# A change to a kernel

A Trainium2 kernel in raw Bass. Each change is traced through the code before it is run; then its result is given, and at the end why.

## The inputs

From the reference program:

~~~python
kernel_name = 'mk_adj_preln_d4_adj_r2_a3d23a'
~~~

The reference program's inputs, by name, type and shape:

~~~text
x: float32 [1354, 256]
adj: float32 [1354, 1354]
L0_gnn_W_sa: float32 [256, 256]
L0_gnn_a_sa: float32 [1, 512]
L0_gnn_W_gcnb: float32 [256, 256]
L0_gnn_b_gcnb: float32 [256]
L0_gnn_Wa: float32 [1, 512]
L0_gnn_ba: float32 [1]
L0_gnn_Wb: float32 [1, 512]
L0_gnn_bb: float32 [1]
L1_gnn_W: float32 [4, 64, 64]
L1_gnn_V: float32 [4, 2, 64, 1]
L1_gnn_enc_bn_gamma: float32 [256]
L1_gnn_enc_bn_beta: float32 [256]
L1_gnn_enc_mlp_W: float32 [256, 256]
L1_gnn_enc_mlp_b: float32 [256]
L1_gnn_enc_mlp_bn_gamma: float32 [256]
L1_gnn_enc_mlp_bn_beta: float32 [256]
L1_gnn_dec_mlp_W: float32 [256, 256]
L1_gnn_dec_mlp_b: float32 [256]
L1_gnn_dec_mlp_bn_gamma: float32 [256]
L1_gnn_dec_mlp_bn_beta: float32 [256]
L2_gnn_W: float32 [256, 256]
L2_gnn_b: float32 [256]
L3_gnn_weight: float32 [256, 256]
L3_gnn_bias: float32 [256]
~~~

## The kernel

This version passes the check below. Parts that the changes do not touch are left out, as marked.

~~~python
from contextlib import ExitStack
import concourse.bass as bass
from concourse import mybir
F32 = mybir.dt.float32
F16 = mybir.dt.float16
ALU = mybir.AluOpType
ACT = mybir.ActivationFunctionType
AX_X = mybir.AxisListType.X
ds = bass.ds
P = 128
LN_EPS = 1e-5
BN_EPS = 1e-6
L0_EPS = 1e-5
ADJ_EPS = 1e-8
NORM_EPS = 1e-8
def gnn_stack(nc, x_in, adj_t, weights, blocks, cols, rows, out):
    N = out.shape[0]
    D = out.shape[1]
    T = -(-N // P)
    NP = T * P
    W = adj_t.shape[1]
    NC = 3
    C = W // NC
    LAST = N - (T - 1) * P
    F = D // P
    H = 4
    DH = D // H
    RING = 4
    assert F == 2 and C * NC == W and C <= 512 and W >= N
    (W_SA, W_SA_T, MLP_E, MLP_D, W_L2, W_L3) = range(6)
    (W_BD, W_BD_T) = range(2)
    (E_G, E_B, EM_B, EM_G, EM_BB, DM_B, DM_G, DM_BB) = range(8)
    R_GCNB, R_L2B, R_L3B, R_BA = 0, D, 2 * D, 3 * D
    NR = 3 * D + 2
    with ExitStack() as ctx:
        def sb(name, width, dt=F32):
            return ctx.enter_context(nc.sbuf_tensor("sb_" + name, [P, width], dt))
        def sem(name):
            return ctx.enter_context(nc.semaphore(name))
# ... lines 40 to 58 left out
        DG = D + 2
# ... lines 60 to 90 left out
        ps = ctx.enter_context(nc.psum_tensor("ps", [P, 8, 512], F32))
# ... lines 92 to 97 left out
        TR = -(-T // 2)
        NCONST = 11
        spill = nc.dram_tensor("spill", [2 * T * P, W], F32, kind="Internal").ap()
        def fm(a, width=NP):
            return a[:, :].rearrange("p (f n) -> p f n", f=F)
        def chunks(a, f=0, width=NP):
            return a[:, f * width:f * width + W].rearrange("p (c n) -> p c n", c=NC)
# ... lines 105 to 129 left out
        tile_arg, tile_tanh, tile_exp, tile_masked, tile_used, tile_summed = (
            sem("tile_arg"), sem("tile_tanh"), sem("tile_exp"), sem("tile_masked"), sem("tile_used"), sem("tile_summed"))
# ... lines 132 to 148 left out
        X_CUTS = (0, 4, 8, T)
        CD = 4
# ... lines 151 to 153 left out
        HALVES = ((0, CD), (CD, T))
# ... lines 155 to 159 left out
        num_copied, elu_relu, elu_exp, aff_act, aff_dve, ncol_ready = (
            sem("num_copied"), sem("elu_relu"), sem("elu_exp"), sem("aff_act"), sem("aff_dve"), sem("ncol_ready"))
        MISC = ([("frow", hd, c) for hd in range(H) for c in range(NC)]
                + [(k, pr, c) for pr in range(2) for k, n in (("sums", 2), ("spread", NC)) for c in range(n)])
        ER = -(-T // 4)
        SR = DH + 1
        ST = 512 // SR
        N0, NE, ND, N3 = T, H * T, 2 * T, T
        B0, BE, BD, B3 = 0, N0, N0 + NE, N0 + NE + ND
        def node_block(a, f, q):
            return a[:, :].rearrange("p (t d) -> p t d", d=D)[:, 4 * q:min(4 * q + 4, T), f * P:(f + 1) * P]
        def bank_block(bank, q):
            k = min(4, T - 4 * q)
            return ps[:, bank, 0:k * P].rearrange("p (t d) -> p t d", d=P)
        def by_node(dst, bank, k):
            for c0, c1_, nu in ((0, ER - 1, 4), (ER - 1, ER, T - 4 * (ER - 1))):
                yield (dst[:, 4 * c0:4 * (c1_ - 1) + nu].rearrange("p (c u) -> p c u", u=nu),
                       ps[:, bank, 0:4 * 96].rearrange("p (u c r) -> p c u r", u=4, c=3)[:, c0:c1_, 0:nu, k])
        block = ctx.enter_context(nc.Block())
        @block.sync
        def _(sp):
            for k in range(3):
                a, b = X_CUTS[k], X_CUTS[k + 1]
                sp.dma_start(x[:, a * D:b * D].rearrange("p (t d) -> p t d", d=D),
                             x_in[a * P:b * P, :].rearrange("(t p) d -> p t d", p=P)).then_inc(x_ld[k], 16)
            def load_w(dst, src, s):
                sp.dma_start(dst.rearrange("p (f n) -> p f n", f=F),
                             src.rearrange("(f p) n -> p f n", p=P)).then_inc(s, 16)
            load_w(a2, cols["a2"], w0_loaded)
            load_w(wt[:, W_SA_T * F * D:(W_SA_T + 1) * F * D], weights[W_SA_T], w0_loaded)
# ... lines 190 to 238 left out
        def _(pool):
            own = [0]
            def link(ins):
                own[0] += 1
                ins.then_inc(pool_own, 1)
                pool.wait_ge(pool_own, own[0])
            link(pool.memset(ident[:, :], 0.0))
            link(pool.memset(epsv[:, :], ADJ_EPS))
            pool.affine_select(out=ident[:, :], in_=ident[:, :], compare_op=ALU.not_equal, fill=1.0, base=0,
                               pattern=[[-1, P]], channel_multiplier=1).then_inc(consts, 1)
            pool.affine_select(out=epsv[:, T - 1:T], in_=epsv[:, T - 1:T], compare_op=ALU.is_ge, fill=0.0,
                               base=LAST - 1, pattern=[[0, 1]], channel_multiplier=-1).then_inc(consts, 1)
            pool.memset(ones[:, :], 1.0).then_inc(consts, 1)
            pool.memset(ones16[:, :], 1.0).then_inc(consts, 1)
# ... lines 253 to 259 left out
            def norm_power(layer):
                for k, (a, b) in enumerate(HALVES):
                    pool.wait_ge(lnvar, 2 * layer + k + 1)
                    link(pool.tensor_tensor(rstd[:, a:b], lnt[:, 4 * T + a:4 * T + b], mhalf[:, a:b], ALU.pow))
                    pool.tensor_tensor(nmr[:, a:b], lnt[:, 5 * T + a:5 * T + b], rstd[:, a:b], ALU.mult)\
                        .then_inc(lnpow, 1)
            def batch_power(k, blocks_=range(F)):
                for f in blocks_:
                    pool.wait_ge(bn_var, F * k + f + 1)
                    pool.tensor_tensor(bnv[:, f:f + 1], bnv[:, f:f + 1], mhalf[:, 0:1], ALU.pow).then_inc(bn_pow, 1)
            def node_values(j, base):
                pool.wait_ge(tile_used, base + j - 1)
                pool.tensor_copy(vs[:, ds((j % 2) * D, D)], h[:, ds(j * D, D)]).then_inc(vs_ready, 1)
            def sum_weights(j, base, before):
                pool.wait_ge(tile_masked, base + j + 1)
                pool.wait_ge(tile_summed, before + j)
                pool.tensor_tensor(s_acc[:, 0:W], s_acc[:, 0:W], ring[:, ds(((base + j) % RING) * W, W)],
                                   ALU.add).then_inc(tile_summed, 1)
            norm_power(0)
# ... lines 279 to 281 left out
            def sum_adjacency(j):
                pool.tensor_tensor(d_acc[:, 0:W], d_acc[:, 0:W], at[:, ds(j * W, W)],
                                   ALU.add).then_inc(tile_summed, 1)
                pool.wait_ge(tile_summed, j + 1)
# ... lines 286 to 308 left out
            def pair_values(pr, j):
                pool.tensor_copy(vs[:, ds(((pr * T + j) % 2) * P, P)],
                                 h[:, ds(j * D + pr * P, P)]).then_inc(vs_ready, 1)
# ... lines 312 to 337 left out
        def _(act):
            act.preload_act_table(ACT.Exp)
            act.wait_ge(consts, NCONST)
            def norm_apply(layer, halves=(0, 1), split=False):
                for k in halves:
                    a, b = HALVES[k]
                    act.wait_ge(lnpow, 2 * layer + k + 1)
                    for t in range(a, b):
                        act.activation(h[:, t * D:(t + 1) * D], x[:, t * D:(t + 1) * D], ACT.Relu,
                                       bias=nmr[:, t:t + 1], scale=rstd[:, t:t + 1]).then_inc(h_done, 1)
                    if split:
                        act.wait_ge(h_done, T * layer + b)
                        act.activation(h_hi[:, a * D:b * D], h[:, a * D:b * D], ACT.Copy).then_inc(h16_hi, 1)
            def copy_aggregate(done, count, dst):
                act.wait_ge(done, count)
                act.activation(chunks(dst), ps[:, 0:NC, 0:C], ACT.Copy).then_inc(agg_copied, 1)
# ... lines 354 to 361 left out
            def score_exp(j):
                act.wait_ge(tile_arg, j + 1)
                act.wait_ge(r3_copied, 8)
                act.activation(ring[:, ds((j % RING) * W, W)], tt[:, ds((j % 2) * W, W)], ACT.Exp,
                               bias=srt[:, ds(j, 1)], scale=-1.0).then_inc(tile_exp, 1)
# ... lines 367 to 385 left out
            norm_apply(1)
            def tanh(base, m, head_of, node_of):
                act.activation(tt[:, ds((m % 3) * W, W)], frow[:, ds(head_of(m) * W, W)], ACT.Tanh,
                               bias=f2[:, ds(head_of(m) * T + node_of(m), 1)], scale=0.5).then_inc(tile_tanh, 1)
            def exp(base, m):
                act.wait_ge(tile_tanh, base - BE + m + 1)
                act.wait_ge(tile_used, base + m - RING + 1)
                act.wait_ge(ring_saved, BE + NE if base == BD else base + m - RING + 1)
                act.wait_ge(f2_copied, 2 * H)
                act.activation(ring[:, ds(((base + m) % RING) * W, W)], tt[:, ds((m % 3) * W, W)], ACT.Exp,
                               scale=0.5).then_inc(tile_exp, 1)
            def tiles(base, a, b, head_of, node_of):
                with act.Fori(a, b) as m:
                    act.wait_ge(tile_exp, base + m - 1)
                    if base == BE:
                        act.wait_ge(frow_ready, NC * ((m + 1) // T) + NC)
                    act.wait_ge(f2_copied, 2 * H)
                    tanh(base, m + 1, head_of, node_of)
                    exp(base, m)
            def batch_affine(k, dst, src):
                act.wait_ge(bn_cols, F * k + 1)
                act.activation(chunks(dst), src, ACT.Identity, bias=bnv[:, 2 * F:2 * F + 1],
                               scale=bnv[:, F:F + 1]).then_inc(aff_act, 1)
            def elu_exp_part(n, f, nbias, ready, count):
                e = frow[:, 2 * f * W:(2 * f + 1) * W]
                act.wait_ge(ready, count)
                act.activation(e.rearrange("p (c n) -> p c n", c=NC), ps[:, f * NC:(f + 1) * NC, 0:C], ACT.Relu,
                               bias=nbias, scale=-1.0).then_inc(elu_relu, 1)
                act.wait_ge(elu_relu, n + 1)
                act.activation(e, e, ACT.Exp, scale=-1.0).then_inc(elu_exp, 1)
# ... lines 416 to 436 left out
            SPLIT = T + 6
# ... lines 438 to 468 left out
        def _(dve):
            own = [0]
            def link(ins):
                own[0] += 1
                ins.then_inc(dve_own, 1)
                dve.wait_ge(dve_own, own[0])
            def note(ins):
                own[0] += 1
                ins.then_inc(dve_own, 1)
            def row_stats(t):
                dve.bn_stats(stats[:, ds(t * 6, 6)], x[:, ds(t * D, D)]).then_inc(stats_done, 1)
            def norm_half(layer, half):
                a, b = HALVES[half]
                dve.wait_ge(stats_done, T * layer + b)
                s = stats[:, :].rearrange("p (t k) -> p k t", k=6)[:, :, a:b]
                total, diff, m2, d2, var, nmean = (lnt[:, k * T + a:k * T + b] for k in range(6))
                note(dve.tensor_tensor(total, s[:, 1], s[:, 4], ALU.add))
                note(dve.tensor_tensor(diff, s[:, 1], s[:, 4], ALU.subtract))
                link(dve.tensor_tensor(m2, s[:, 2], s[:, 5], ALU.add))
                note(dve.tensor_tensor(d2, diff, diff, ALU.mult))
                note(dve.tensor_scalar(nmean, total, -0.5, None, ALU.mult))
                link(dve.tensor_scalar(m2, m2, 1.0 / D, LN_EPS, ALU.mult, ALU.add))
                dve.scalar_tensor_tensor(var, d2, 0.25, m2, ALU.mult, ALU.add).then_inc(lnvar, 1)
            def round_stats(layer, r):
                for t in range(2 * r, min(2 * r + 2, T)):
                    row_stats(t)
                    for half, (a, b) in enumerate(HALVES):
                        if t == b - 1:
                            norm_half(layer, half)
            def copy_transposes(batch, dst):
                for r in range(TR):
                    dve.wait_ge(tr_done, batch * TR + r + 1)
                    k = min(2, T - 2 * r) * P
                    dve.tensor_copy(fm(dst)[:, :, 2 * r * P:2 * r * P + k],
                                    ps[:, 6 + r % 2, 0:F * 2 * P].rearrange("p (f n) -> p f n", f=F)[:, :, 0:k])\
                       .then_inc(tr_copied, 1)
            def copy_aggregate(done, count, dst):
                dve.wait_ge(done, count)
                dve.tensor_copy(chunks(dst, 1), ps[:, NC:2 * NC, 0:C]).then_inc(agg_copied, 1)
            def copy_rows(n, bank):
                dve.wait_ge(rows_mm, n)
                for a, b, w in ((0, 32 * (ER - 1), 512), (32 * (ER - 1), 96, NP - 512 * (ER - 1))):
                    dve.tensor_copy(row_buf[a:b, 0:w], ps[a:b, bank, 0:w]).then_inc(rows_copied, 1)
            def on_diagonal(values, done):
                for j in range(T):
                    d = at[:, j * W + j * P:j * W + min((j + 1) * P, W)]
                    dve.scalar_tensor_tensor(d, ident[:, 0:d.shape[1]], values[:, j:j + 1], d, ALU.mult,
                                             ALU.add).then_inc(done, 1)
# ... lines 517 to 522 left out
            def cast(j):
                dve.wait_ge(adj_ld[j], 16)
                dve.tensor_copy(at[:, j * W:(j + 1) * W], landing[j]).then_inc(cast_dve, 1)
            def low_parts(layer):
                for k, (a, b) in enumerate(HALVES):
                    dve.wait_ge(h16_hi, 2 * layer + k + 1)
                    dve.tensor_tensor(h_lo[:, a * D:b * D], h[:, a * D:b * D], h_hi[:, a * D:b * D],
                                      ALU.subtract).then_inc(h16_done, 1)
# ... lines 531 to 560 left out
            def score_arg(j):
                dve.scalar_tensor_tensor(tt[:, ds((j % 2) * W, W)], frow[:, 0:W], sr99[:, ds(j, 1)],
                                         frow[:, W:2 * W], ALU.add, ALU.max).then_inc(tile_arg, 1)
            def mask(n, j):
                dve.wait_ge(tile_exp, n + 1)
                w = ring[:, ds((n % RING) * W, W)]
                dve.tensor_tensor(w, w, at[:, ds(j * W, W)], ALU.mult).then_inc(tile_masked, 1)
# ... lines 568 to 594 left out
            def l0_mix(r):
                dve.wait_ge(np_mm, r + 1)
                for u in range(min(2, T - 2 * r)):
                    t = 2 * r + u
                    dve.scalar_tensor_tensor(e_pair[r % 2][:, u * D:(u + 1) * D], ps[:, r % 4, u * D:(u + 1) * D],
                                             ca[:, t:t + 1], xb[:, t * D:(t + 1) * D], ALU.mult, ALU.add)\
                       .then_inc(np_mixed, 1)
            def degrees():
                link(dve.tensor_scalar(dmax, ps[:, 7, 384:384 + T], 1.0, None, ALU.max))
                link(dve.reciprocal(dinv, dmax))
                note(dve.tensor_scalar(deg1, dmax, 1.0, None, ALU.add))
                link(dve.tensor_scalar(ndeg1, dmax, -1.0, -1.0, ALU.mult, ALU.add))
                dve.sem_inc(dinv_ready, 1)
# ... lines 608 to 639 left out
            def misc(*name):
                u = MISC.index(name)
                dve.wait_ge(misc_mm, u + 1)
                return 6 + u % 2
            def copy_frow(hd):
                for c in range(NC):
                    b = misc("frow", hd, c)
                    a = hd * W + c * C
                    dve.tensor_copy(frow[:, a:a + C], ps[:, b, 0:C]).then_inc(frow_ready, 1)
                    dve.wait_ge(frow_ready, NC * hd + c + 1)
                    dve.sem_inc(misc_read, 1)
# ... lines 651 to 656 left out
            def masks(first, j0, j1):
                with dve.Fori(j0, j1) as j:
                    mask(first + j, j)
            def copy_head(hd):
                b, pr = hd % 2, hd // 2
                mine, other = b * DH, (1 - b) * DH
                banks = ps[:, b * NC:(b + 1) * NC, 0:C]
                dve.wait_ge(tile_used, BE + (hd + 1) * T)
                dve.tensor_scalar(chunks(rinv, pr)[mine:mine + DH], banks[other:other + DH], 0.25, None,
                                  ALU.max).then_inc(head_copied, 1)
                if hd < H - 1:
                    dve.tensor_copy(chunks(ga, pr)[mine:mine + DH], banks[mine:mine + DH]).then_inc(head_copied, 1)
            def invert(pr):
                for k in range(2):
                    b = misc("sums", pr, k)
                    n = min(ST, T - k * ST)
                    link(dve.reciprocal(rcol[:, 2 * k * ST:2 * (k * ST + n)].rearrange("p (t s) -> p t s", s=2),
                                        ps[:, b, 0:n * SR].rearrange("p (t r) -> p t r", r=SR)[:, :, 0:SR:DH]))
                    dve.sem_inc(misc_read, 1)
                dve.tensor_copy(rbc.rearrange("p (k d) -> p k d", d=DH),
                                rcol[:, :].unsqueeze(2).to_broadcast([P, 2 * T, DH])).then_inc(rbc_ready, 1)
            def normalise(pr, chunks_=range(NC)):
                for c in chunks_:
                    b = misc("spread", pr, c)
                    w = min(4 * P, W - c * 4 * P)
                    a = pr * NP + c * 4 * P
                    note(dve.tensor_copy(rinv[:, a:a + w], ps[:, b, 0:w]))
                    dve.tensor_tensor(ga[:, a:a + w], ga[:, a:a + w], ps[:, b, 0:w], ALU.mult)\
                       .then_inc(norm_ready, 1)
                    dve.wait_ge(norm_ready, NC * pr + c + 1)
                    dve.sem_inc(misc_read, 1)
            for hd in range(H):
# ... lines 689 to 694 left out
                if hd == 2:
                    masks(first, 3, T - 1)
                    invert(0)
                    masks(first, T - 1, T)
                elif hd == 3:
                    masks(first, 3, 6)
                    normalise(0, range(2))
                    masks(first, 6, T - 1)
                    normalise(0, range(2, NC))
                    masks(first, T - 1, T)
                else:
                    masks(first, 3, T)
            def batch_stats(k, f, src, gamma, beta):
                for c in range(NC):
                    last = dve.bn_stats(bnst[:, (f * NC + c) * 6:(f * NC + c + 1) * 6], src(c, min(C, N - c * C)))
                    (link if c == NC - 1 else note)(last)
                link(dve.bn_aggr(bnag[:, f * 2:(f + 1) * 2], bnst[:, f * NC * 6:(f + 1) * NC * 6]))
                mean, var = bnag[:, 2 * f:2 * f + 1], bnag[:, 2 * f + 1:2 * f + 2]
                rs_, a, b = (bnv[:, i * F + f:i * F + f + 1] for i in range(3))
                dve.tensor_scalar(rs_, var, BN_EPS, None, ALU.add).then_inc(bn_var, 1)
                dve.wait_ge(bn_pow, F * k + f + 1)
                link(dve.tensor_tensor(a, rs_, col(gamma, f), ALU.mult))
                link(dve.tensor_tensor(b, mean, a, ALU.mult))
                dve.tensor_tensor(b, col(beta, f), b, ALU.subtract).then_inc(bn_cols, 1)
            def batch_affine(k, dst, src):
                dve.wait_ge(bn_cols, F * k + 2)
                dve.tensor_scalar(chunks(dst, 1), src, bnv[:, F + 1:F + 2], bnv[:, 2 * F + 1:2 * F + 2],
                                  ALU.mult, ALU.add).then_inc(aff_dve, 1)
            def elu(n, f, which, residual, dst, done):
                e = frow[:, 2 * f * W:(2 * f + 1) * W].rearrange("p (c n) -> p c n", c=NC)
                v = ps[:, f * NC:(f + 1) * NC, 0:C]
                dve.wait_ge(elu_exp, n + 1)
                if residual is None:
                    dve.scalar_tensor_tensor(chunks(dst, f), e, -1.0, v, ALU.add, ALU.max).then_inc(done, 1)
                    return
                link(dve.scalar_tensor_tensor(chunks(dst, f), e, ncol[:, (2 * which + 1) * F + f:(2 * which + 1) * F + f + 1],
                                              v, ALU.add, ALU.max))
                dve.scalar_tensor_tensor(dst[:, f * NP:f * NP + W], dst[:, f * NP:f * NP + W],
                                         col((EM_B, DM_B)[which], f), residual[:, f * NP:f * NP + W],
                                         ALU.add, ALU.add).then_inc(done, 1)
            def col(i, f):
                return colv[:, f * 8 + i:f * 8 + i + 1]
            def in_ga(f):
                return lambda c, n: ga[:, f * NP + c * C:f * NP + c * C + n]
            def projected_stats(f):
                dve.wait_ge(proj_mm, f + 1)
                batch_stats(0, f, lambda c, n: ps[:, f * NC + c, 0:n], E_G, E_B)
            projected_stats(0)
            copy_head(H - 1)
            invert(1)
            dve.wait_ge(num_copied, 1)
            normalise(1)
            projected_stats(1)
            batch_affine(0, gb, ps[:, NC:2 * NC, 0:C])
            masks(BD, 0, 3)
            dve.wait_ge(aff_dve, 1)
            dve.wait_ge(aff_act, 1)
            for f in range(F):
                elu(f, f, 0, gb, ga, mlp_sum)
                dve.wait_ge(mlp_sum, f + 1)
                batch_stats(1, f, in_ga(f), EM_G, EM_BB)
            batch_affine(1, ht, chunks(ga, 1))
            def average(q):
                dve.wait_ge(tile_used, BD + T * (q + 1))
                dve.tensor_tensor(chunks(ga, q), ps[:, q * NC:(q + 1) * NC, 0:C], chunks(rinv, q),
                                  ALU.mult).then_inc(norm_dec, 1)
            masks(BD, 3, T)
            for q in range(ER):
                dve.wait_ge(emb_mm, ER + q + 1)
                dve.tensor_copy(node_block(h, 1, q), bank_block(6 + (ER + q) % 2, q)).then_inc(emb_dve, 1)
            masks(BD + T, 0, 3)
            average(0)
            masks(BD + T, 3, 7)
            elu(F, 0, 0, None, gb, dec_ready)
            masks(BD + T, 7, T)
            dve.wait_ge(tile_masked, BD + ND)
            on_diagonal(deg1, diag_added)
            average(1)
            elu(F + 1, 1, 0, None, gb, dec_ready)
            dve.wait_ge(dec_ready, F)
            for f in range(F):
                elu(2 * F + f, f, 1, gb, ga, mlp_sum)
                dve.wait_ge(mlp_sum, F + f + 1)
                batch_stats(2, f, in_ga(f), DM_G, DM_BB)
            batch_affine(2, ht, chunks(ga, 1))
            for r in range(TR):
                dve.wait_ge(tr_done, 2 * TR + r + 1)
                a, b = 2 * r * D, min(2 * r + 2, T) * D
                dve.tensor_tensor(x[:, a:b], x[:, a:b], ps[:, 6 + r % 2, 0:b - a], ALU.add).then_inc(tr_copied, 1)
                if r:
                    dve.wait_ge(tr_copied, 2 * TR + r)
                    round_stats(2, r - 1)
            dve.wait_ge(tr_copied, 3 * TR)
            round_stats(2, TR - 1)
            low_parts(1)
            copy_aggregate(agg_done, 2, ga)
            def l2_scale(r):
                dve.wait_ge(np_mm, TR + r + 1)
                for u in range(min(2, T - 2 * r)):
                    dve.scalar_tensor_tensor(e_pair[r % 2][:, u * D:(u + 1) * D], ps[:, r % 4, u * D:(u + 1) * D],
                                             dinv[:, 2 * r + u:2 * r + u + 1], rowv[:, R_L2B:R_L2B + D], ALU.mult,
                                             ALU.add).then_inc(np_mixed, 1)
            l2_scale(0)
            for r in range(TR):
                if r:
                    dve.wait_ge(np_done, TR + r)
                if r + 1 < TR:
                    l2_scale(r + 1)
                if r:
                    round_stats(3, r - 1)
                a, k = 2 * r * D, min(2, T - 2 * r) * D
                dve.wait_ge(np_mixed, T + min(2 * r + 2, T))
                dve.scalar_tensor_tensor(x[:, a:a + k], e_pair[r % 2][:, 0:k], 0.0, x[:, a:a + k], ALU.max,
                                         ALU.add).then_inc(np_done, 1)
            dve.wait_ge(np_done, 2 * TR)
            round_stats(3, TR - 1)
            copy_transposes(3, ht)
            def square_norms(a, b):
                for t in range(a, b):
                    dve.wait_ge(hn_copied, t + 1)
                    note(dve.scalar_tensor_tensor(gb[:, t * D:(t + 1) * D], h[:, t * D:(t + 1) * D], 1.0,
                                                  h[:, t * D:(t + 1) * D], ALU.mult, ALU.mult,
                                                  accum_out=n2[:, t:t + 1]))
            def norm_floor(half):
                a, b = HALVES[half]
                dve.wait_ge(dve_own, own[0])
                dve.tensor_scalar(n2[:, a:b], n2[:, a:b], NORM_EPS * NORM_EPS, None, ALU.max).then_inc(nrm_done, 1)
            def unit_rows(half):
                dve.wait_ge(nrm_pow, half + 1)
                for t in range(*HALVES[half]):
                    dve.tensor_scalar(ga[:, t * D:(t + 1) * D], h[:, t * D:(t + 1) * D], nsum[:, t:t + 1], None,
                                      ALU.mult).then_inc(hn_done, 1)
            square_norms(*HALVES[0])
            norm_floor(0)
            square_norms(HALVES[1][0], HALVES[1][0] + 3)
            unit_rows(0)
            square_norms(HALVES[1][0] + 3, T)
            norm_floor(1)
            for r in range(TR):
                if r == 2:
                    unit_rows(1)
                dve.wait_ge(hi_done, r + 1)
                k = min(2, T - 2 * r)
                hi = fm(h_hi)[:, :, 2 * r * P:(2 * r + k) * P]
                dve.tensor_tensor(fm(h_lo)[:, :, 2 * r * P:(2 * r + k) * P],
                                  ps[:, 6 + r % 2, 0:F * 2 * P].rearrange("p (f n) -> p f n", f=F)[:, :, 0:k * P],
                                  hi, ALU.subtract).then_inc(tr_copied, 1)
            dve.wait_ge(agg_done, 2)
            dve.wait_ge(diag_added, T)
            on_diagonal(ndeg1, diag_removed)
            dve.wait_ge(diag_removed, T)
            with dve.Fori(0, T) as j:
                dve.wait_ge(sim_exp, NC * j + NC)
                w = ring[:, ds(((B3 + j) % RING) * W, W)]
                dve.scalar_tensor_tensor(w, at[:, ds(j * W, W)], epsv[:, ds(j, 1)], w, ALU.add, ALU.mult)\
                   .then_inc(tile_masked, 1)
            dve.tensor_tensor(x[:, :].rearrange("p (t d) -> p t d", d=D), x[:, :].rearrange("p (t d) -> p t d", d=D),
                              rowv[:, R_L3B:R_L3B + D].unsqueeze(1).to_broadcast([P, T, D]), ALU.add)\
               .then_inc(bias_done, 1)
            copy_rows(4, 6)
            dve.wait_ge(cols_mm, 4)
            for d, v in by_node(rs, 7, 0):
                link(dve.tensor_scalar(d, v, 1e-30, None, ALU.max))
            link(dve.reciprocal(rs, rs))
            copy_aggregate(tile_used, B3 + T, ga)
            dve.wait_ge(bias_done, 1)
            for t in range(T):
                dve.wait_ge(tr_done, 5 * TR + t // 2 + 1)
                a = (t % 2) * D
                last = dve.scalar_tensor_tensor(x[:, t * D:(t + 1) * D], ps[:, 6 + (t // 2) % 2, a:a + D],
                                                rs[:, t:t + 1], x[:, t * D:(t + 1) * D], ALU.mult, ALU.add)
                last.then_inc(np_done, 1)
        @block.tensor
        def _(pe):
            pe.wait_ge(consts, NCONST)
            def weight(i, f):
                return wt[:, (i * F + f) * D:(i * F + f + 1) * D]
            def to_feature_major(batch, src, ready, base, every=1):
                for r in range(TR):
                    pe.wait_ge(ready, base + min(2 * r + 2, T))
                    if r >= 2:
                        pe.wait_ge(tr_copied, batch * TR + r - 1)
                    for f in range(F):
                        for u in range(min(2, T - 2 * r)):
                            a = (2 * r + u) * D + f * P
                            last = pe.transpose(ps[:, 6 + r % 2, f * 2 * P + u * P:f * 2 * P + (u + 1) * P],
                                                src[:, a:a + P], ident[:, :])
                    last.then_inc(tr_done, 1)
            def to_node_major(batch, src):
                for r in range(TR):
                    if r >= 2:
                        if batch == 5:
                            pe.wait_ge(np_done, 2 * TR + 2 * (r - 1))
                        else:
                            pe.wait_ge(tr_copied, batch * TR + r - 1)
                    for u in range(min(2, T - 2 * r)):
                        for f in range(F):
                            a = f * NP + (2 * r + u) * P
                            last = pe.transpose(ps[:, 6 + r % 2, u * D + f * P:u * D + (f + 1) * P],
                                                src[:, a:a + P], ident[:, :])
                    last.then_inc(tr_done, 1)
            def node_product(dst, src, t, rhs, n):
                for f in range(F):
                    last = pe.matmul(dst, src[:, f * NP + t * P:f * NP + (t + 1) * P], rhs(f)[:, 0:n],
                                     start=f == 0, stop=f == F - 1)
                return last
            def keep_clock(n, bank):
                with pe.Fori(0, n):
                    for _ in range(4):
                        pe.matmul(ps[:, bank, 384:512], ident[:, :], ident[:, :], start=True, stop=True)
            def node_rows(bank, src, values):
                for f, v in enumerate(values):
                    for c in range(ER):
                        w = min(512, NP - 512 * c)
                        last = pe.matmul(ps[32 * c:32 * c + 32, bank, 0:w], v,
                                         src[:, f * NP + 512 * c:f * NP + 512 * c + w], start=f == 0,
                                         stop=f == len(values) - 1)
                last.then_inc(rows_mm, 1)
            def node_columns(n, bank):
                pe.wait_ge(rows_copied, 2 * n)
                for u in range(4):
                    k = 32 * len(range(u, T, 4))
                    last = pe.transpose(ps[:, bank, u * 96:u * 96 + k], row_buf[0:k, u * P:(u + 1) * P],
                                        ident[0:k, 0:k])
                last.then_inc(cols_mm, 1)
            def aggregate(k):
                def tile(j, start, stop):
                    for f in range(F):
                        for part in (h_hi, h_lo):
                            for c in range(NC):
                                last = pe.matmul(ps[:, f * NC + c, 0:C], part[:, ds(j * D + f * P, P)],
                                                 at[:, ds(j * W + c * C, C)], start=start and part is h_hi,
                                                 stop=stop and part is h_lo)
                    return last
                pe.wait_ge(h16_done, k + 1)
                tile(0, True, False)
                with pe.Fori(1, CD) as j:
                    tile(j, False, False)
                pe.wait_ge(h16_done, k + 2)
                with pe.Fori(CD, T - 1) as j:
                    if k == 0:
                        pe.wait_ge(cast_act, j - CD + 1)
                        pe.wait_ge(cast_dve, CD)
                    tile(j, False, False)
                if k == 0:
                    pe.wait_ge(cast_act, T - CD)
                tile(T - 1, False, True).then_inc(agg_done, 1)
            def weighted(base, vbase):
                def tile(j, slot, start, stop):
                    pe.wait_ge(vs_ready, vbase + j + 1)
                    pe.wait_ge(tile_masked, base + j + 1)
                    for f in range(F):
                        for c in range(NC):
                            last = pe.matmul(ps[:, f * NC + c, 0:C], vs[:, slot * D + f * P:slot * D + (f + 1) * P],
                                             ring[:, ds(((base + j) % RING) * W + c * C, C)], start=start, stop=stop)
                    last.then_inc(tile_used, 1)
                return tile
            pe.wait_ge(w0_loaded, 16 * NW0)
            for d in range(F):
                for f in range(F):
                    last = pe.matmul(ps[:, 0, d * 2:d * 2 + 2], weight(W_SA_T, f)[:, d * P:(d + 1) * P],
                                     a2[:, f * 2:f * 2 + 2], start=f == 0, stop=f == F - 1)
            last.then_inc(c0_mm, 1)
            to_feature_major(0, h, h_done, 0)
            pe.wait_ge(c0_copied, 1)
            pe.wait_ge(tr_copied, TR)
            node_rows(7, ht, [r3[:, f * 32:(f + 1) * 32] for f in range(F)])
            pe.wait_ge(cb_ready, F)
            for c in range(NC):
                for f in range(F):
                    last = pe.matmul(ps[:, 2 + c, 0:C], cb[:, f * P:(f + 1) * P],
                                     ht[:, f * NP + c * C:f * NP + (c + 1) * C], start=f == 0, stop=f == F - 1)
            last.then_inc(srow_mm, 1)
            node_columns(1, 6)
            pe.wait_ge(cast_dve, CD)
            pe.wait_ge(srow_copied, 1)
            aggregate(0)
            pe.wait_ge(agg_copied, 2)
            pe.wait_ge(wl0_loaded, 16 * NWL0)
            pe.wait_ge(r3_copied, 8)
            for t in range(T):
                if t >= 2:
                    pe.wait_ge(xb_added, 2 * (t - 1))
                node_product(ps[:, 6 + t % 2, 0:DG], ga, t, lambda f: wg[:, f * DG:(f + 1) * DG], DG)\
                    .then_inc(xb_mm, 1)
            tile = weighted(B0, 0)
            tile(0, 0, True, False)
            with pe.Fori(1, T - 2, 2) as j:
                tile(j, 1, False, False)
                tile(j + 1, 0, False, False)
            tile(T - 2, 1, False, False)
            pe.wait_ge(tile_summed, 2 * T)
            pe.wait_ge(xb_added, 2 * T)
            node_rows(6, s_acc, [ones[:, 0:32]])
            for t in range(T):
                pe.matmul(ps[:, 7, 384 + t:385 + t], d_acc[:, t * P:(t + 1) * P], ones16[:, 0:1], start=True, stop=True)
            tile(T - 1, 0, False, True)
            node_columns(2, 7)
            def node_products(src, i, read_before):
                for r in range(TR):
                    if r >= 4:
                        pe.wait_ge(np_mixed, read_before + 2 * (r - 3))
                    for u in range(min(2, T - 2 * r)):
                        last = node_product(ps[:, r % 4, u * D:(u + 1) * D], src, 2 * r + u, lambda f: weight(i, f), D)
                    last.then_inc(np_mm, 1)
            pe.wait_ge(agg_copied, 4)
            node_products(gb, W_SA, 0)
            pe.wait_ge(w_loaded, 16 * NWR)
            pe.wait_ge(np_mixed, T)
            for pr in range(F):
                last = pe.matmul(ps[:, 0, pr * 8:pr * 8 + 8], wbd[:, (W_BD_T * F + pr) * P:(W_BD_T * F + pr + 1) * P],
                                 vb[:, pr * 8:(pr + 1) * 8], start=True, stop=True)
            last.then_inc(c1_mm, 1)
            pe.wait_ge(dinv_ready, 1)
            to_feature_major(1, h, h_done, T)
            pe.wait_ge(cb_ready, F + H)
            pe.wait_ge(tr_copied, 2 * TR)
            def misc(*name):
                u = MISC.index(name)
                if u >= 2:
                    pe.wait_ge(misc_read, u - 1)
                return 6 + u % 2
            def make_frow(hd):
                pr = hd // 2
                for c in range(NC):
                    b = misc("frow", hd, c)
                    pe.matmul(ps[:, b, 0:C], cb[:, hd * P:(hd + 1) * P],
                              ht[:, pr * NP + c * C:pr * NP + (c + 1) * C], start=True, stop=True)\
                      .then_inc(misc_mm, 1)
            node_rows(1, ht, [c1[:, f * 32:(f + 1) * 32] for f in range(F)])
            make_frow(0)
            node_columns(3, 2)
            def gather_sums(pr):
                pe.wait_ge(head_copied, 4 * pr + 4 if pr == 0 else 2 * H - 1)
                for k in range(2):
                    b = misc("sums", pr, k)
                    for t in range(k * ST, min((k + 1) * ST, T)):
                        last = pe.transpose(ps[:, b, (t - k * ST) * SR:(t - k * ST + 1) * SR],
                                            rinv[0:SR, pr * NP + t * P:pr * NP + (t + 1) * P], ident[0:SR, 0:SR])
                    last.then_inc(misc_mm, 1)
            def spread_inverse(pr, chunks_=range(NC)):
                pe.wait_ge(rbc_ready, pr + 1)
                for c in chunks_:
                    b = misc("spread", pr, c)
                    for t in range(4 * c, min(4 * c + 4, T)):
                        last = pe.transpose(ps[:, b, (t - 4 * c) * P:(t - 4 * c + 1) * P],
                                            rbc[:, t * P:(t + 1) * P], ident[:, :])
                    last.then_inc(misc_mm, 1)
            def project(which, pr):
                for c in range(NC):
                    last = pe.matmul(ps[:, pr * NC + c, 0:C], wbd[:, (which * F + pr) * P:(which * F + pr + 1) * P],
                                     ga[:, pr * NP + c * C:pr * NP + (c + 1) * C], start=True, stop=True)
                last.then_inc(proj_mm, 1)
            pe.wait_ge(f2_copied, 2 * H)
            for hd in range(H):
                b = hd % 2
                if hd >= 2:
                    pe.wait_ge(head_copied, 2 * (hd - 1))
                def enc_tile(j, par, start, stop):
                    n = hd * T + j
                    pe.wait_ge(vs_ready, T + n + 1)
                    pe.wait_ge(tile_masked, BE + n + 1)
                    for c in range(NC):
                        last = pe.matmul(ps[:, b * NC + c, 0:C], vs[:, (b * 2 + par) * P:(b * 2 + par + 1) * P],
                                         ring[:, ds(((BE + n) % RING) * W + c * C, C)], start=start, stop=stop)
                    return last.then_inc(tile_used, 1)
                s = (hd * T) % 2
                enc_tile(0, s, True, False)
                if hd < H - 1:
                    make_frow(hd + 1)
                if hd == 3:
                    spread_inverse(0, range(2))
                with pe.Fori(1, 5, 2) as j:
                    enc_tile(j, 1 - s, False, False)
                    enc_tile(j + 1, s, False, False)
                if hd == 2:
                    gather_sums(0)
                if hd == 3:
                    spread_inverse(0, range(2, NC))
                with pe.Fori(5, T - 2, 2) as j:
                    enc_tile(j, 1 - s, False, False)
                    enc_tile(j + 1, s, False, False)
                if hd == H - 1:
                    pe.wait_ge(norm_ready, NC)
                    pe.wait_ge(head_copied, 2 * (H - 1))
                    project(W_BD, 0)
                enc_tile(T - 2, 1 - s, False, False)
                enc_tile(T - 1, s, False, True)
            def mlp_part(i, fi, fo):
                for c in range(NC):
                    last = pe.matmul(ps[:, fo * NC + c, 0:C], weight(i, fi)[:, fo * P:(fo + 1) * P],
                                     gb[:, fi * NP + c * C:fi * NP + (c + 1) * C], start=fi == 0, stop=fi == F - 1)
                return last
            gather_sums(1)
            spread_inverse(1)
            pe.wait_ge(norm_ready, 2 * NC)
            project(W_BD, 1)
            pe.wait_ge(aff_act, 1)
            mlp_part(MLP_E, 0, 0)
            pe.wait_ge(misc_read, len(MISC))
            keep_clock(2, 7)
            pe.wait_ge(aff_dve, 1)
            mlp_part(MLP_E, 1, 0).then_inc(mlp_mm, 1)
            mlp_part(MLP_E, 0, 1)
            mlp_part(MLP_E, 1, 1).then_inc(mlp_mm, 1)
            def embedding_to_node_major(f):
                for q in range(ER):
                    n = f * ER + q
                    if n >= 2:
                        pe.wait_ge(emb_act, min(n - 1, ER))
                        if n > ER + 1:
                            pe.wait_ge(emb_dve, n - 1 - ER)
                    for t in range(4 * q, min(4 * q + 4, T)):
                        last = pe.transpose(ps[:, 6 + n % 2, (t - 4 * q) * P:(t - 4 * q + 1) * P],
                                            ht[:, f * NP + t * P:f * NP + (t + 1) * P], ident[:, :])
                    last.then_inc(emb_mm, 1)
            keep_clock(5, 7)
            pe.wait_ge(aff_act, 2)
            embedding_to_node_major(0)
            for pr in range(2):
                def dec_tile(j, u, start, stop):
                    n, s = pr * T + j, pr * T + u
                    pe.wait_ge(vs_ready, T + NE + n + 1)
                    pe.wait_ge(loaded[s % 2], 16 * (n // 2 + 1))
                    pe.wait_ge(tile_masked, BD + n + 1)
                    for b, tile_ in ((0, back[:, s % RING * W:(s % RING + 1) * W]),
                                     (1, ring[:, (BD + s) % RING * W:((BD + s) % RING + 1) * W])):
                        for c in range(NC):
                            last = pe.matmul(ps[b * DH:(b + 1) * DH, pr * NC + c, 0:C],
                                             vs[:, s % 2 * P + b * DH:s % 2 * P + (b + 1) * DH],
                                             tile_[:, c * C:(c + 1) * C], start=start, stop=stop)
                    last.then_inc(tile_used, 1)
                dec_tile(0, 0, True, False)
                if pr == 1:
                    pe.wait_ge(norm_dec, 1)
                    project(W_BD_T, 0)
                with pe.Fori(1, 9, RING) as j:
                    for u in range(RING):
                        dec_tile(j + u, 1 + u, False, False)
                if pr == 0:
                    pe.wait_ge(aff_dve, 2)
                    embedding_to_node_major(1)
                else:
                    pe.wait_ge(dec_ready, 1)
                    mlp_part(MLP_D, 0, 0)
                dec_tile(9, 9, False, False)
                dec_tile(10, 10, False, True)
            pe.wait_ge(norm_dec, 2)
            project(W_BD_T, 1)
            pe.wait_ge(emb_dve, ER)
            keep_clock(3, 7)
            pe.wait_ge(dec_ready, F)
            mlp_part(MLP_D, 1, 0).then_inc(mlp_mm, 1)
            mlp_part(MLP_D, 0, 1)
            mlp_part(MLP_D, 1, 1).then_inc(mlp_mm, 1)
            keep_clock(12, 7)
            pe.wait_ge(aff_act, 3)
            pe.wait_ge(aff_dve, 3)
            to_node_major(2, ht)
            pe.wait_ge(tr_copied, 3 * TR)
            keep_clock(4, 7)
            pe.wait_ge(diag_added, T)
            aggregate(2)
            pe.wait_ge(agg_copied, 6)
            node_products(ga, W_L2, T)
            keep_clock(4, 7)
            to_feature_major(3, h, h_done, 3 * T)
            pe.wait_ge(tr_copied, 4 * TR)
            for t in range(T):
                if t >= 2:
                    pe.wait_ge(hn_copied, t - 1)
                node_product(ps[:, t % 2, 0:D], ht, t, lambda f: weight(W_L3, f), D).then_inc(hn_mm, 1)
            to_feature_major(4, ga, hn_done, 0)
            pe.wait_ge(tr_copied, 5 * TR)
            def similarity(j):
                for c in range(NC):
                    if c < 2:
                        pe.wait_ge(sim_exp, NC * j + c - 1)
                    else:
                        pe.wait_ge(sim_exp, NC * j + 1)
                    pairs = [(a, b, f) for a, b in ((h_hi, h_hi), (h_hi, h_lo), (h_lo, h_hi)) for f in range(F)]
                    for k, (a, b, f) in enumerate(pairs):
                        if k == 0:
                            pe.wait_ge(tr_copied, 5 * TR)
                        last = pe.matmul(psf[:, ds((6 + (j + c) % 2) * 512, C)], a[:, ds(f * NP + j * P, P)],
                                         b[:, f * NP + c * C:f * NP + (c + 1) * C], start=k == 0,
                                         stop=k == len(pairs) - 1)
                    last.then_inc(sim_mm, 1)
            def similarity_first():
                for c in range(NC):
                    if c == 2:
                        pe.wait_ge(sim_exp, 1)
                    pairs = [(a, b, f) for a, b in ((h_hi, h_hi), (h_hi, h_lo), (h_lo, h_hi)) for f in range(F)]
                    for k, (a, b, f) in enumerate(pairs):
                        last = pe.matmul(ps[:, 6 + c % 2, 0:C], a[:, f * NP:f * NP + P],
                                         b[:, f * NP + c * C:f * NP + (c + 1) * C], start=k == 0,
                                         stop=k == len(pairs) - 1)
                    last.then_inc(sim_mm, 1)
            tile = weighted(B3, T + NE + ND)
            similarity_first()
            similarity(1)
            tile(0, 0, True, False)
            with pe.Fori(1, T - 2, 2) as j:
                similarity(j + 1)
                tile(j, 1, False, False)
                similarity(j + 2)
                tile(j + 1, 0, False, False)
            similarity(T - 1)
            tile(T - 2, 1, False, False)
            pe.wait_ge(tile_summed, 3 * T + 1)
            node_rows(6, s_acc, [ones[:, 0:32]])
            tile(T - 1, 0, False, True)
            node_columns(4, 7)
            pe.wait_ge(agg_copied, 8)
            to_node_major(5, ga)
def kernel(**inputs):
    import numpy as np
    import concourse.bacc as bacc
    from concourse.bass_utils import run_bass_kernel_spmd
    a = {k: np.ascontiguousarray(v) for k, v in inputs.items()}
    n, d = a["x"].shape
    tiles = -(-n // P)
    width = -(-n // 3) * 3
    heads, dh = a["L1_gnn_W"].shape[:2]
    def zeros(*shape):
        return np.zeros(shape, np.float32)
    x = zeros(tiles * P, d)
    x[:n] = a["x"]
    adj_t = zeros(tiles * P, width)
    adj_t[:n, :n] = a["adj"].T
    bd, bdt, vb = zeros(d, P), zeros(d, P), zeros(d, 2 * heads)
    for i in range(heads):
        rows_, c = slice(i * dh, (i + 1) * dh), (i % 2) * dh
        bd[rows_, c:c + dh] = a["L1_gnn_W"][i]
        bdt[rows_, c:c + dh] = a["L1_gnn_W"][i].T
        vb[rows_, 2 * i] = a["L1_gnn_V"][i, 0, :, 0]
        vb[rows_, 2 * i + 1] = a["L1_gnn_V"][i, 1, :, 0]
    mats = [a["L0_gnn_W_sa"], a["L0_gnn_W_sa"].T, a["L1_gnn_enc_mlp_W"].T,
            a["L1_gnn_dec_mlp_W"].T, a["L2_gnn_W"], a["L3_gnn_weight"]]
    wa, wb, asa = a["L0_gnn_Wa"][0], a["L0_gnn_Wb"][0], a["L0_gnn_a_sa"][0]
    names = ["enc_bn_gamma", "enc_bn_beta", "enc_mlp_b", "enc_mlp_bn_gamma", "enc_mlp_bn_beta",
             "dec_mlp_b", "dec_mlp_bn_gamma", "dec_mlp_bn_beta"]
    arrays = {
        "in_x": x, "in_adj_t": adj_t, "in_mats": np.ascontiguousarray(np.stack(mats)),
        "in_blocks": np.ascontiguousarray(np.stack([bd, bdt])),
        "in_a2": np.ascontiguousarray(np.stack([asa[:d], asa[d:]], 1)),
        "in_wg": np.concatenate([a["L0_gnn_W_gcnb"], np.stack([wa[:d], wb[:d]], 1)], 1),
        "in_wr": np.ascontiguousarray(np.stack([wa[d:], wb[d:]], 1)),
        "in_vb": vb,
        "in_colv": np.ascontiguousarray(np.stack([a["L1_gnn_" + k] for k in names], 1)),
        "in_rows": np.concatenate([a["L0_gnn_b_gcnb"], a["L2_gnn_b"], a["L3_gnn_bias"], a["L0_gnn_ba"],
                                   a["L0_gnn_bb"]])[None],
    }
    nc = bacc.Bacc("TRN2", target_bir_lowering=False, num_devices=1)
    ap = {k: nc.dram_tensor(k, v.shape, mybir.dt.from_np(v.dtype), kind="ExternalInput").ap()
          for k, v in arrays.items()}
    out = nc.dram_tensor("out_0", (n, d), F32, kind="ExternalOutput").ap()
    gnn_stack(nc, ap["in_x"], ap["in_adj_t"], ap["in_mats"], ap["in_blocks"],
              {k: ap["in_" + k] for k in ("a2", "wg", "wr", "vb", "colv")}, ap["in_rows"], out)
    return run_bass_kernel_spmd(nc, [arrays], core_ids=[0]).results[0]["out_0"]
~~~

## The check

Each version is built for the chip and then run in the instruction-level simulator with its race detector on. The run must end, and the outputs must be finite and agree with the reference within bounds. A version can fail by a data race, a semaphore race, a deadlock, NaN or inf, wrong values, a read of memory that it has not written, or a refusal by the build. The simulator fills memory that was never written with NaN and refuses most reads of bytes that still belong to an earlier tile.

## Change 1, to the kernel above

~~~diff
--- before.py
+++ after.py
@@ -869,8 +869,10 @@
             pe.wait_ge(consts, NCONST)
             def weight(i, f):
                 return wt[:, (i * F + f) * D:(i * F + f + 1) * D]
-            def to_feature_major(batch, src, ready, base, every=1):
+            def to_feature_major(batch, src, ready, base):
                 for r in range(TR):
+                    if batch and r:
+                        keep_clock(1, 5)
                     pe.wait_ge(ready, base + min(2 * r + 2, T))
                     if r >= 2:
                         pe.wait_ge(tr_copied, batch * TR + r - 1)
@@ -900,7 +902,7 @@
                 return last
             def keep_clock(n, bank):
                 with pe.Fori(0, n):
-                    for _ in range(4):
+                    for _ in range(2):
                         pe.matmul(ps[:, bank, 384:512], ident[:, :], ident[:, :], start=True, stop=True)
             def node_rows(bank, src, values):
                 for f, v in enumerate(values):
@@ -999,6 +1001,7 @@
                     last.then_inc(np_mm, 1)
             pe.wait_ge(agg_copied, 4)
             node_products(gb, W_SA, 0)
+            keep_clock(8, 5)
             pe.wait_ge(w_loaded, 16 * NWR)
             pe.wait_ge(np_mixed, T)
             for pr in range(F):
@@ -1085,6 +1088,7 @@
                     last = pe.matmul(ps[:, fo * NC + c, 0:C], weight(i, fi)[:, fo * P:(fo + 1) * P],
                                      gb[:, fi * NP + c * C:fi * NP + (c + 1) * C], start=fi == 0, stop=fi == F - 1)
                 return last
+            keep_clock(4, 7)
             gather_sums(1)
             spread_inverse(1)
             pe.wait_ge(norm_ready, 2 * NC)
@@ -1092,7 +1096,7 @@
             pe.wait_ge(aff_act, 1)
             mlp_part(MLP_E, 0, 0)
             pe.wait_ge(misc_read, len(MISC))
-            keep_clock(2, 7)
+            keep_clock(4, 7)
             pe.wait_ge(aff_dve, 1)
             mlp_part(MLP_E, 1, 0).then_inc(mlp_mm, 1)
             mlp_part(MLP_E, 0, 1)
@@ -1108,7 +1112,7 @@
                         last = pe.transpose(ps[:, 6 + n % 2, (t - 4 * q) * P:(t - 4 * q + 1) * P],
                                             ht[:, f * NP + t * P:f * NP + (t + 1) * P], ident[:, :])
                     last.then_inc(emb_mm, 1)
-            keep_clock(5, 7)
+            keep_clock(14, 7)
             pe.wait_ge(aff_act, 2)
             embedding_to_node_major(0)
             for pr in range(2):
@@ -1142,22 +1146,22 @@
             pe.wait_ge(norm_dec, 2)
             project(W_BD_T, 1)
             pe.wait_ge(emb_dve, ER)
-            keep_clock(3, 7)
+            keep_clock(6, 7)
             pe.wait_ge(dec_ready, F)
             mlp_part(MLP_D, 1, 0).then_inc(mlp_mm, 1)
             mlp_part(MLP_D, 0, 1)
             mlp_part(MLP_D, 1, 1).then_inc(mlp_mm, 1)
-            keep_clock(12, 7)
+            keep_clock(24, 7)
             pe.wait_ge(aff_act, 3)
             pe.wait_ge(aff_dve, 3)
             to_node_major(2, ht)
             pe.wait_ge(tr_copied, 3 * TR)
-            keep_clock(4, 7)
+            keep_clock(8, 7)
             pe.wait_ge(diag_added, T)
             aggregate(2)
             pe.wait_ge(agg_copied, 6)
             node_products(ga, W_L2, T)
-            keep_clock(4, 7)
+            keep_clock(10, 7)
             to_feature_major(3, h, h_done, 3 * T)
             pe.wait_ge(tr_copied, 4 * TR)
             for t in range(T):
~~~

### Trace

1. Hunks in order.
- `to_feature_major` drops the parameter `every` and gains `if batch and r: keep_clock(1, 5)`. This touches PSUM bank 5, columns 384:512, for batches 1, 3 and 4.
- The `keep_clock` body goes from 4 to 2 matmuls per trip.
- New `keep_clock(8, 5)` after `node_products(gb, W_SA, 0)`: bank 5.
- New `keep_clock(4, 7)` before `gather_sums(1)`: bank 7.
- Trip counts change at existing calls: 2 to 4, 5 to 14, 3 to 6, 12 to 24, 4 to 8, 4 to 10, all on bank 7.
- No semaphore, SBUF buffer or shape is added.

2. Names and signature. Is `keep_clock` defined when `to_feature_major` first calls it? The function is defined later in the same engine body. The first call is `to_feature_major(0, h, h_done, 0)`, which comes after every one of those definitions and in any case skips the branch because `batch` is 0. The dropped `every` is passed by none of the calls: `(0, h, h_done, 0)`, `(1, h, h_done, T)`, `(3, h, h_done, 3 * T)`, `(4, ga, hn_done, 0)`. The tensor body is printed whole, so no hidden call exists. `pe.Fori(0, 1)` is a one-trip loop; `masks(first, T - 1, T)` already builds a one-trip loop on another engine. Closed.

3. Operands. The matmul reads `ident` (128x128 F32) for both operands and writes 128 F32 columns inside one 2 KiB bank. That is legal on TensorE. `ident` is final before `pe.wait_ge(consts, NCONST)` passes, as its producing instruction feeds `consts`. Nothing printed rewrites it afterwards.

4. Sizes. `HALVES` and the decoder loop (`dec_tile(10, 10, False, True)`) give T = 11, so TR = 6, ER = 3, and W lies between 1281 and 1408. C = W/3 is then at least 427, so columns 384:512 of banks 0 to 5 do overlap aggregate data. The placement of every bank 5 call therefore matters.

5. `keep_clock(8, 5)`. Who last wrote and read bank 5? `weighted(B0, 0)` wrote it (f = 1, c = 2 gives 1*3+2 = 5). Its reader is the DVE's `dve.tensor_copy(chunks(dst, 1), ps[:, NC:2 * NC, 0:C]).then_inc(agg_copied, 1)`. The PE runs `pe.wait_ge(agg_copied, 4)` before `node_products`. Each aggregate gives two increments, one from ACT and one from DVE: 2 after `aggregate(0)`, 4 after layer 0. Reaching 4 needs both layer-0 copies complete, because the total up to then is exactly 4. Bank 5 is idle at that point. `l0_mix` reads `ps[:, r % 4, ...]`, banks 0 to 3 only. `c1` uses bank 0. No collision.

6. Batch 1 of `to_feature_major`. With r = 1..5, each trip first writes bank 5, then waits `h_done`, then transposes to bank 6 + r % 2. Between step 5 and here the PE writes only banks 0 (c1), 6 and 7, so no engine has fresh data in bank 5 to read. Afterwards `node_rows(1, ...)` uses bank 1, `make_frow(0)` 6 and 7, `node_columns(3, 2)` bank 2. Bank 5 is next written by `enc_tile` for head 1 (b = 1, c = 2), which opens with `start=True`. The Trainium skill's PSUM page says such a first matmul clears the bits over the bank and overwrites, so the identity sums left behind do not enter the result. Closed by `enc_tile(0, s, True, False)`.

7. Does a start on bank 5 clear someone else's open accumulation? In batches 1, 3 and 4 the open groups are none: transposes in 6 and 7 do not accumulate, and each `node_product` group ends with f = 1 before the next instruction. Closed.

8. Batch 3. Bank 5 was last written by `aggregate(2)`. The reader is the DVE's `copy_aggregate(agg_done, 2, ga)`, counted in `agg_copied`. The PE runs `pe.wait_ge(agg_copied, 6)`, i.e. 4 + 2, before `node_products(ga, W_L2, T)` and hence before `to_feature_major(3, ...)`. `l2_scale` reads banks 0 to 3. Safe at r = 1, r = 3 and r = 5 alike.

9. Batch 4. The PE has since written banks 0 and 1 (`hn_mm`, `t % 2`) and 6/7. A reader of those may still be running, but it is in another bank. Bank 5 is still without a reader. Its next use is `weighted(B3, ...)`, whose `tile(0, 0, True, False)` starts afresh, and its next read waits `tile_used` at B3 + T. The evacuations of banks 6/7 (`hi_done`, then `tr_copied`) stay guarded by the unchanged `pe.wait_ge(tr_copied, batch * TR + r - 1)`.

10. Deadlock question for the in-loop call: `keep_clock` contains no wait and no increment, so the dependency between `ready`, `tr_copied` and `tr_done` is unchanged. `last.then_inc(tr_done, 1)` still binds to a transpose, since `last` is not assigned in `keep_clock`. Closed.

11. `keep_clock(4, 7)` before `gather_sums(1)`: the riskiest placement, because bank 7 is a `misc` ring bank and the call precedes the `misc_read` wait. MISC indices: frow 0..11, sums(0) 12, 13, spread(0) 14, 15, 16, sums(1) 17, 18, spread(1) 19, 20, 21. Bank 7 holds odd indices, so its last content is 15, spread(0, c = 1). Its readers are the two instructions of `normalise(0, range(2))` at c = 1. Are both finished?

12. The PE, in head 3, runs `pe.wait_ge(norm_ready, NC)` before `project(W_BD, 0)`. `norm_ready` reaches 3 only after the c = 2 multiply. Between, the DVE itself ran `dve.wait_ge(norm_ready, NC * pr + c + 1)` for c = 1, so the c = 1 multiply is complete. The preceding `note(dve.tensor_copy(rinv..., ps[:, b, 0:w]))` is earlier on the same engine; the VectorE page says the next operation does not start until the pipe empties, and DVE is strict FIFO, so that PSUM read precedes the multiply's completion. Frow index 11 and sums index 13 are older on the same DVE queue, their reads guarded by the earlier `misc_read` waits. Bank 7 is free here.

13. Does another engine read bank 7 meanwhile? `projected_stats(0)` reads banks 0..2, `copy_head(H - 1)` reads 3..5, and `invert(1)` waits for `misc_mm` at 18 before reading. `misc_mm` is not incremented by `keep_clock`. The ACT lines are partly left out, but the only PE data in bank 7 at this time comes from `misc`, whose visible consumers are DVE functions ending in `dve.sem_inc(misc_read, 1)`.

14. After it, `gather_sums(1)` transposes seven blocks of 65 columns, 0:455, into bank 7, overlapping 384:512. Both writers are TensorE, whose matmuls start and complete in order per the Trainium skill's TensorE page, so the transposes land last. Columns 455:512 are not read: `invert` reads `0:n * SR`.

15. The changed trip counts: 4x2 = 8 matmuls (was 8), 14x2 = 28 (was 20), 6x2 = 12 (was 12), 24x2 = 48 (was 48), 8x2 = 16 (was 16), 10x2 = 20 (was 16). Guards stand in place: `misc_read` at 22 for the first two, `emb_dve` at ER for the third, with no bank 7 write until `to_node_major(2, ht)` for the fourth, `tr_copied` at 18 for the fifth, and still no bank 7 producer for the sixth. A longer run adds no overlap because the next bank 7 producer is the PE itself.

16. Forecast. No step leaves an unordered access, an altered count or a clobbered sum. The riskiest new write is bank 7 before `gather_sums(1)`, closed by `pe.wait_ge(norm_ready, NC)`; the bank 5 writes are closed by the `agg_copied` waits at 4 and 6. The remaining doubt is how the race detector judges the noted copy in step 12. The expectation is a pass.

Verdict before the run: it passes the check (chance of passing: 93 in 100).

### Result

The version passed the check.

## Why change 1 passed

A near version failed with a data race:

~~~text
PsumBankConflict: PSUM bank conflict (core 0): PE WRITE(ps) and the earlier Activation READ(ps) both use PSUM bank 5, partitions 64-95, and nothing orders them: the earlier instruction is Activation instruction #153 and engine PE is only synchronized with Activation instructions through #151.
Prior Instruction I-893 : ACT Activation wait:S[tile_used]>=55 out=[dt.float32@sb_ga_set+181632:[[2816, 64], [1, 1356]]] in=[dt.float32@ps_set+263680:[[4096, 64], [512, 3], [1, 452]], 0, 1, 0] func=ActivationFunctionType.Copy  update:S[num_copied]++1
[cut]
~~~

From that version to this one:

~~~diff
--- before.py
+++ after.py
@@ -1089,7 +1089,6 @@
                                      gb[:, fi * NP + c * C:fi * NP + (c + 1) * C], start=fi == 0, stop=fi == F - 1)
                 return last
-            keep_clock(3, 7)
+            keep_clock(4, 7)
             gather_sums(1)
-            keep_clock(2, 5)
             spread_inverse(1)
             pe.wait_ge(norm_ready, 2 * NC)
~~~

The easiest place to break is the new `keep_clock(4, 7)` before `gather_sums(1)`. It runs right after head 3's last `enc_tile`, while other engines still empty that head's banks.

The near version shows the danger. Its extra line `keep_clock(2, 5)`, after `gather_sums(1)`, wrote PSUM bank 5 while the Activation copy I-893 (`wait:S[tile_used]>=55`, three banks, `S[num_copied]++1`) could still be reading partitions 64-95. `gather_sums(1)` waits only for DVE counts: `head_copied` at `2 * H - 1`, and `misc_read` inside `misc`. The PE learns of the Activation copy through `dve.wait_ge(num_copied, 1)`, `normalise(1)` and the last `misc_read` wait inside `spread_inverse(1)`, which comes later. The message says the PE was synchronized only through Activation #151, while the reader is #153.

The passing version drops that line and writes bank 7 alone there. Bank 7 last held `misc` index 15, whose DVE reads end before `pe.wait_ge(norm_ready, NC)` passes. The bank 5 calls that remain sit behind `agg_copied` at 4 and 6.

The rule comes from the message and from the Trainium skill's PSUM page: two engines on one bank and quadrant need an order, whatever the addresses.

The trace in hindsight. The forecast was right. Steps 11 and 12 decided it, and steps 5 and 8 closed bank 5.

Step 12 overstates the VectorE page with "the next operation does not start until the pipe empties": the page adds that a next op that is not held starts earlier. The simulator accepted the order, which settles step 16's doubt for the checker; on the chip, not run.

Steps 5 and 13 rested partly on left-out lines: the layer-0 Activation copy and the Activation reads. The message adds an Activation read of three banks, bank 5 among them, after `tile_used` 55, which step 13's list of readers lacks; bank 7 is not touched by it. The message's C of 452 fits step 4's bound, and 55 equals 11 + 44 with T = 11.

To carry over. When clock-keeping matmuls are added between real PE work, list every engine that may still read the chosen PSUM bank at that point, and find the PE wait that covers each reader, including waits that reach it only through another engine.
